# A change to a kernel

A Trainium2 kernel in raw Bass. Each change is traced through the code before it is run; then its result is given, and at the end why.

## The inputs

The reference program's inputs, by name, type and shape:

~~~text
x: float32 [512, 768]
src: int32 [8704]
dst: int32 [8704]
edge_type_3: int32 [8704]
edge_type_4: int32 [8704]
L0_gnn_W1: float32 [768, 6144]
L0_gnn_a_src1: float32 [8, 768]
L0_gnn_a_dst1: float32 [8, 768]
L0_gnn_b1: float32 [6144]
L0_gnn_W2: float32 [6144, 768]
L0_gnn_a_src2: float32 [1, 768]
L0_gnn_a_dst2: float32 [1, 768]
L0_gnn_b2: float32 [768]
L1_gnn_W1: float32 [3, 768, 768]
L1_gnn_q1: float32 [768, 4]
L1_gnn_k1: float32 [768, 4]
L1_gnn_b1: float32 [768]
L1_gnn_W2: float32 [3, 768, 768]
L1_gnn_q2: float32 [768, 1]
L1_gnn_k2: float32 [768, 1]
L1_gnn_b2: float32 [768]
L2_gnn_W1: float32 [4, 768, 768]
L2_gnn_root1: float32 [768, 768]
L2_gnn_b1: float32 [768]
L2_gnn_W2: float32 [4, 768, 768]
L2_gnn_root2: float32 [768, 768]
L2_gnn_b2: float32 [768]
L2_gnn_W3: float32 [4, 768, 768]
L2_gnn_root3: float32 [768, 768]
L2_gnn_b3: float32 [768]
L3_gnn_W1: float32 [768, 768]
L3_gnn_b1: float32 [768]
L3_gnn_W2: float32 [768, 768]
L3_gnn_b2: float32 [768]
~~~

## The kernel

This version passes the check below. Parts that the changes do not touch are left out, as marked.

~~~python
from contextlib import ExitStack
import concourse.bass as bass
import numpy as np
from concourse import mybir
F32 = mybir.dt.float32
F32R = mybir.dt.float32r
BF16 = mybir.dt.bfloat16
F16 = mybir.dt.float16
I16 = mybir.dt.int16
I32 = mybir.dt.int32
ALU = mybir.AluOpType
ACT = mybir.ActivationFunctionType
P = 128
N = 512
D = 768
E = 8704
NB = N // P
KB = D // P
HW = D // 2
HEADS0 = 8
HEADS1 = 4
REL3 = 3
REL4 = 4
CH = E // P
NEG = -1.0e30
# ... lines 26 to 37 left out
def early_loads(nc, ctx):
    early = ctx.enter_context(nc.sbuf_tensor("early", [P, NB * D + 8 * HW], F32))
# ... lines 40 to 44 left out
def split_early(early):
    acc = early[:, 0:NB * D].rearrange("p (m f) -> p m f", m=NB)
# ... lines 47 to 55 left out
def count_and_weigh(nc, shared, x, weights, attn1, bias_rows, counts, masks, flag):
    edges, wkq, hidden_bias = shared["edges"], shared["wkq"], shared["hidden_bias"]
    with ExitStack() as ctx:
        def sb(name, shape, dt):
            return ctx.enter_context(nc.sbuf_tensor(name, shape, dt))
        def sem(name):
            return ctx.enter_context(nc.semaphore(name))
# ... lines 63 to 65 left out
        first = sb("first", [P, CH], F32)
# ... lines 67 to 77 left out
        total = sb("total", [P, NB, N], F32)
# ... lines 79 to 96 left out
        mask = src_hot[:, 4 * NB:8 * NB]
        ps = ctx.enter_context(nc.psum_tensor("count_ps", [P, 2, NB, N], F32))
# ... lines 99 to 145 left out
        def _(sp):
# ... lines 147 to 157 left out
            for done, (slot, half) in enumerate(order):
                if done == 5:
                    acc, w_raw, _ = split_early(early)
# ... lines 161 to 219 left out
        def _(act):
            def copy(dst, src, bias=0.0, scale=1.0):
                return nc.scalar.activation(dst, src, ACT.Copy, bias=bias, scale=scale)
# ... lines 223 to 461 left out
def graph_layers(nc, shared, x, weights, attn0, attn1, attn2, bias_cols, bias_rows, counts, masks, flag, kept, out):
# ... lines 463 to 465 left out
    with ExitStack() as ctx:
        def sb(name, shape, dt):
            return ctx.enter_context(nc.sbuf_tensor(name, shape, dt))
        def sem(name):
            return ctx.enter_context(nc.semaphore(name))
# ... lines 471 to 475 left out
        acc, w_raw, hv = split_early(early)
        multi = sb("multi", [P, NB * D], F32)
        mask = sb("edge_mask", [P, NB, N], BF16)
        xt = sb("xt", [P, 2, N], F32)
        yt = sb("yt", [P, 2, N], F32)
        v_bc = sb("v_bc", [P, N], F32)
        r_den = sb("r_den", [P, N], F32)
# ... lines 483 to 488 left out
        al_part = sb("al_part", [P, 8, NB], F32)
        al = sb("al", [P, 2, 2, NB], F32)
        al1 = sb("al1", [P, 2, REL3, HEADS1, NB], F32)
        kc = sb("kc", [P, HEADS1, NB, 2], F32)
        ks = sb("ks", [P, 2, 2, NB], F32)
        ks1 = sb("ks1", [P, 2, REL3, HEADS1, NB], F32)
        mx = sb("mx", [P, NB], F32)
        mx1 = sb("mx1", [P, REL3, HEADS1, NB], F32)
        uv = sb("uv", [P, 2, NB], F32)
        uv1 = sb("uv1", [P, 2, REL3, HEADS1, NB], F32)
        uvc = sb("uvc", [P, REL3, HEADS1, NB, 4], F32)
        zc = sb("zc", [P, 2, NB], F32)
# ... lines 501 to 506 left out
        rows = [wide[i][:].rearrange("p a (m f) -> p a m f", m=NB) for i in range(3)]
        cols_y = [wide[i][:].rearrange("p a (k n) -> p a k n", k=KB) for i in (2, 1)]
        prob_sets = [prob, cols_x]
        count16 = [multi[:, 1024 * r:1024 * (r + 1)].bitcast(I16).rearrange("p (m n) -> p m n", m=NB) for r in range(3)]
        vec = multi[:, 1024:1024 + 2 * D].rearrange("p (a f) -> p a f", a=2)
        vec4 = multi[:].rearrange("p (a f) -> p a f", a=NB)
        resid = multi[:].rearrange("p (m f) -> p m f", m=NB)
        scale_bc = multi[:, 1024:].rearrange("p (r n) -> p r n", r=REL4)
        y_tiles = [yt[:, 0], yt[:, 1], multi[:, 2560:2560 + N]]
        acc_flat = acc.rearrange("p m f -> p (m f)")
# ... lines 517 to 523 stand in the diff
        pick_f = yt[0:4, 0, 0:2]
        sel_f = xt[:, 1, 0:24]
        yt_row = yt[:].rearrange("p a n -> p (a n)")[:, 0:D]
        b_row = yt[:].rearrange("p a n -> p (a n)")[:, 0:D]
        xt_row = xt[:].rearrange("p a n -> p (a n)")[:, 0:D]
        ps = ctx.enter_context(nc.psum_tensor("ps", [P, 8, N], F32))
# ... lines 530 to 532 left out
        prod_done = sem("prod_done")
        tile_copied = sem("tile_copied")
        rows_ready = sem("rows_ready")
# ... lines 536 to 541 left out
        uv_ready = sem("uv_ready")
        q_ready = sem("q_ready")
        vb_ready = sem("vb_ready")
# ... lines 545 to 549 left out
        den_read = sem("den_read")
        x_pre = sem("x_pre")
        x_exp = sem("x_exp")
        x_mid = sem("x_mid")
        x_hi = sem("x_hi")
        x_lo = sem("x_lo")
        rows_low = sem("rows_low")
# ... lines 557 to 564 left out
        row_done = sem("row_done")
        row_read = sem("row_read")
        turn_done = sem("turn_done")
        turn_hi = sem("turn_hi")
        turn_lo = sem("turn_lo")
        cnt_hi = sem("cnt_hi")
        cnt_lo = sem("cnt_lo")
        edge_done = sem("edge_done")
        y_done = sem("y_done")
# ... lines 574 to 579 stand in the diff
        back_done = sem("back_done")
        back_hi = sem("back_hi")
        back_lo = sem("back_lo")
        var_ready = sem("var_ready")
        sd_ready = sem("sd_ready")
# ... lines 585 to 602 left out
        def _(pool):
# ... lines 604 to 609 left out
            for i, first in enumerate((0, 24, 64, 88)):
                pool.wait_ge(sel_done, i + 1)
                nc.gpsimd.affine_select(out=sel_f, in_=sel_f, compare_op=ALU.not_equal, fill=1.0, base=-first,
# ... lines 613 to 615 left out
            def weights_low(slot, count):
                for p in range(3):
                    pool.wait_ge(w_high, count + (p + 1))
                    low_of(w_pair[:, slot, 1, 2 * p:2 * p + 2, :], w_raw[:, p],
                           w_pair[:, slot, 0, 2 * p:2 * p + 2, :]).then_inc(w_low, 1)
            def relation_low(first_tile, first_pass):
                for r in range(REL3):
                    for u in range(8):
                        n, m = u // 4, u % 4
# ... lines 625 to 631 stand in the diff
                    weights_low(slot, i * 6 + 3 * slot)
            relation_low(64, 34)
            items = relational_items()
            for i, (h, s, c) in enumerate(items):
                pool.wait_ge(x_hi, W_AT + i + 1)
                if c is not None or (i and items[i - 1][2] is not None):
                    pool.wait_ge(x_lo, W_AT + i)
                if c is None:
                    low_of(prob[:, 1, s % 4, :], y_ring[i % 3], prob[:, 0, s % 4, :]).then_inc(x_lo, 1)
                else:
                    f, part = PIECES[2 * h + c]
                    low_of(cols_x[part, 1, f, :], y_ring[i % 3][part], cols_x[part, 0, f, :]).then_inc(x_lo, 1)
            relation_low(88, 40)
            for t in range(REL3 * NB):
# ... lines 646 to 651 stand in the diff
        @block.tensor
        def _(pe):
            def product(j, m, left, free, value, turned=None):
                if free is not None:
                    pe.wait_ge(free, value)
                for k in range(KB):
# ... lines 658 to 661 left out
                    for a, b in ((0, 0), (0, 1), (1, 0)):
                        mm = nc.tensor.matmul(ps[:, m, 0:HW], left[:, a, k, m * P:(m + 1) * P], w_pair[:, slot_of[0], b, k, :],
                                              start=(k == 0 and a + b == 0), stop=(k == KB - 1 and a == 1))
                mm.then_inc(prod_done, 1)
            slot_of = [0]
            def turn_small(table, width):
                for m in range(NB):
                    mm = nc.tensor.transpose(ps[0:width, 6, m * P:(m + 1) * P], table[:, m, :], ident[:])
                mm.then_inc(misc_done, 1)
# ... lines 671 to 676 left out
            def spread_uv():
                nc.tensor.matmul(ps[:, 7, :], pick[:, 0:1].to_broadcast([4, P]), q_rows, start=True, stop=True)
                nc.tensor.matmul(ps[:, 6, :], pick[:, 1:2].to_broadcast([4, P]), q_rows, start=True, stop=True).then_inc(misc_done, 1)
# ... lines 680 to 693 left out
            def head(h, parity, j_rows, j_out, with_next, with_last):
                if with_next:
                    for u in range(8):
# ... lines 697 to 709 left out
                        elif u == 1:
                            pe.wait_ge(q_ready, h * 2 + 1)
# ... lines 712 to 714 left out
                        elif u == 6:
                            pe.wait_ge(uv_ready, h + 1)
                            turn_small(uvc[:, 0, 0], 4)
                        elif u == 7:
                            pe.wait_ge(q_ready, h * 2 + 2)
# ... lines 720 to 723 left out
                pe.wait_ge(vb_ready, h + 1)
# ... lines 725 to 728 left out
                pe.wait_ge(rows_ready, h * 8 + 8)
# ... lines 730 to 737 left out
            def out_product(x_head, j, before, small_of=None):
                pe.wait_ge(x_lo, x_head * 10 + 10)
                for u in range(8):
# ... lines 741 to 746 left out
                    if small_of is not None:
# ... lines 748 to 752 left out
                        elif u == 1:
                            pe.wait_ge(q_ready, h * 2 + 1)
                            spread_source()
                        elif u == 3:
                            pe.wait_ge(uv_ready, h + 1)
                            turn_small(uvc[:, 0, 0], 4)
                            pe.wait_ge(q_ready, h * 2 + 2)
                            spread_uv()
            for u in range(8):
# ... lines 762 to 764 left out
                else:
                    product(1, u % 4, cols_x, tile_copied, u % 4 + 1)
# ... lines 767 to 774 left out
            pe.wait_ge(kc_ready, 9)
            turn_source()
            pe.wait_ge(q_ready, 17)
            spread_source()
            pe.wait_ge(uv_ready, 9)
# ... lines 780 to 786 stand in the diff
                    pe.wait_ge(x_lo, x_base + s + 1)
                    for m in range(NB):
                        for a in range(2):
                            mm = nc.tensor.matmul(ps[:, 5, 2 * m:2 * m + 2], weights_of[:, a, s, m * P:(m + 1) * P], ones[:, 0:2],
                                                  start=(s + m + a == 0), stop=(s + a == NB), skip_group_check=True)
                    if s == NB - 1:
                        mm.then_inc(misc_done, 1)
                    for m in range(NB):
                        for a, b in ((0, 0), (0, 1), (1, 0)):
                            mm = nc.tensor.matmul(ps[:, m, 0:HW], weights_of[:, a, s, m * P:(m + 1) * P], source[:, b, s, 0:HW],
# ... lines 797 to 802 stand in the diff
                        for a, b in ((0, 0), (0, 1), (1, 0)):
                            mm = nc.tensor.matmul(ps[:, m, 0:HW], weights_of[:, a, s, m * P:(m + 1) * P],
                                                  source[:, b, s, HW:D],
                                                  start=(s + a + b == 0), stop=(s == NB - 1 and a == 1))
                    mm.then_inc(row_done, 1)
            pe.wait_ge(rows_split, NB)
            row_sums(rows[0], prob, 80, acc_added, 69, 0)
            turn(KB, ready=0)
            def max_round(kc_count, q_count, part):
                if part == 0:
                    pe.wait_ge(kc_ready, kc_count)
                    turn_source()
                else:
                    pe.wait_ge(q_ready, q_count)
                    spread_source()
# ... lines 818 to 838 left out
            for r in range(REL3):
                for u in range(8):
# ... lines 841 to 856 left out
                    elif t in (20, 22):
                        g = (t - 20) // 2
                        pe.wait_ge(uv_ready, 10)
                        if g:
                            pe.wait_ge(vb_ready, 9 + g)
                        turn_uv(g)
                    elif t in (21, 23):
                        g = (t - 21) // 2
                        pe.wait_ge(q_ready, 19 + g)
                        spread_uv()
            pe.wait_ge(tile_copied, 88)
            pe.wait_ge(rows_low, 24)
            rounds = REL3 * HEADS1
            for g in range(rounds):
# ... lines 871 to 875 left out
                for s in range(NB):
                    if s == 1 and g + 2 < rounds:
                        pe.wait_ge(vb_ready, 11 + g)
                        turn_uv(g + 2)
                    if s == 3 and g + 2 < rounds:
                        pe.wait_ge(q_ready, 21 + g)
                        spread_uv()
                    pe.wait_ge(x_lo, tile_at(h, r * NB + s) + 1)
                    begin, end = r == 0 and s == 0, r == REL3 - 1 and s == NB - 1
                    for a in range(2):
                        nc.tensor.matmul(ps[:, 4 + h % 2, :], ones[:], prob[:, a, s, :], start=(begin and a == 0), stop=(end and a == 1))
                    for c in range(2):
                        f = chunk0 + c
                        for a, b in ((0, 0), (0, 1), (1, 0)):
                            mm = nc.tensor.matmul(ps[:, 2 * (h % 2) + c, :], rows[r][:, a, s, f * P:(f + 1) * P], prob[:, b, s, :],
                                                  start=(begin and a + b == 0), stop=(end and a == 1))
                    mm.then_inc(p_used, 1)
            pe.wait_ge(x_lo, 140)
            for r in range(REL3):
# ... lines 895 to 920 stand in the diff
                for m in range(NB):
                    mm = nc.tensor.transpose(ps[:, SUM_BANK[count % KB], m * P:(m + 1) * P], cols[:, count % KB, m * P:(m + 1) * P], ident[:])
                mm.then_inc(back_done, 1)
            def edge_sums(number, cnt, back=None, scaled=cols_done, first_back=0):
                pe.wait_ge(cnt_lo, cnt)
                for f in range(KB):
# ... lines 927 to 936 left out
                    nc.tensor.matmul(bank, rows[0][:, 0, 0, f * P:(f + 1) * P], prob[:, 0, 0, :], start=True, stop=False)
# ... lines 938 to 963 left out
            def column_product(j, left, begin, end, turned=None, back=None):
                for f in range(KB):
# ... lines 966 to 975 left out
                    mm.then_inc(prod_done, 2 if f % 3 == 2 else 1)
# ... lines 977 to 979 left out
            pe.wait_ge(row_read, 32)
            pe.wait_ge(den_read, 4)
# ... lines 982 to 1021 left out
        def _(act):
            def copy(dst, src):
                return nc.scalar.activation(dst, src, ACT.Copy)
            def split_high(j, slot, wait=True):
                for p in range(3):
                    act.wait_ge(raw_in[p], j * 16 + 16)
                    if p == 0 and wait:
                        act.wait_ge(prod_done, j * 4 - 4)
                    copy(w_pair[:, slot, 0, 2 * p:2 * p + 2, :], w_raw[:, p]).then_inc(w_high, 1)
            def copy_tile(j, m, n, q, dst, first=False, lows=None, dots_done=None):
                act.wait_ge(prod_done, j * 4 + (m + 1))
                if not first:
                    act.wait_ge(rows_ready, q - 1 if dots_done is None else dots_done)
                if lows is not None and lows > 1:
                    act.wait_ge(rows_low, lows - 1)
                copy(hv[:, m % 2], ps[:, m, 0:HW])
                copy(dst[:, 0, m, n * HW:(n + 1) * HW], ps[:, m, 0:HW]).then_inc(tile_copied, 1)
            def copy_rows(count, width):
                act.wait_ge(misc_done, count)
                copy(q_rows[0:width, :], ps[0:width, 6, :]).then_inc(q_ready, 1)
# ... lines 1042 to 1044 left out
            def copy_uv(count, target):
                act.wait_ge(misc_done, count)
                copy(target[0], ps[:, 7, :])
                copy(target[1], ps[:, 6, :]).then_inc(vb_ready, 1)
# ... lines 1049 to 1109 left out
            act.wait_ge(rows_ready, 8)
# ... lines 1111 to 1118 left out
            for m in range(NB):
                act.wait_ge(acc_added, 64 + NB + m + 1)
                copy(rows[0][:, 0, m, :], acc[:, m, :]).then_inc(rows_top, 1)
# ... lines 1122 to 1132 left out
            def keep(layer):
                act.wait_ge(acc_ready, NB * (layer + 1))
                act.dma_start(kept, acc).then_inc(kept_out, 16)
# ... lines 1136 to 1141 left out
            act.dma_start(mask[:], masks[1]).then_inc(mask_in, 16)
# ... lines 1143 to 1145 left out
            act.dma_start(acc_flat[:, 2048:].bitcast(BF16).rearrange("p (m n) -> p m n", m=NB), masks[2]).then_inc(mask2_in, 16)
            for r in range(REL3):
                for u in range(8):
                    n, m = u // 4, u % 4
                    t = 8 * r + u
                    if t == 7:
                        act.wait_ge(max_done, 13)
                        act.dma_start(mask[:], masks[3]).then_inc(mask_in, 16)
                        for i in range(REL3):
                            act.dma_start(count16[i], counts[SLOT3 + i]).then_inc(cnt_in, 16)
# ... lines 1156 to 1158 left out
                    if t == 0:
                        act.wait_ge(alpha_done, 1)
                        copy(alpha[0:48, :], ps[0:48, 6, :]).then_inc(alpha_hi, 1)
# ... lines 1162 to 1174 left out
            def high_item(i):
                if i >= 1:
                    h, s, c = items[i - 1]
                    if c is None:
# ... lines 1179 to 1183 left out
                        if g < REL3 * HEADS1 and s % 4 == 0:
                            if g >= 2:
                                copy_rows(46 + 2 * g, 4)
                        elif g < REL3 * HEADS1 and s % 4 == 1:
                            copy_uv(47 + 2 * g, uv_sets1[g % 2])
                    else:
                        f, part = PIECES[2 * h + c]
                        high(W_AT + i - 1, y_ring[(i - 1) % 3], cols_x[part, 0, f, :], part)
# ... lines 1192 to 1194 left out
                    stage(i)
            act.dma_start(acc[:, 0:2], attn2.partition_broadcast(P)).then_inc(vec_in, 16)
            act.dma_start(mask[:], masks[1]).then_inc(mask_in, 16)
            for r in range(REL3):
                for u in range(8):
# ... lines 1200 to 1227 stand in the diff
            act.dma_start(cnt16, counts[0]).then_inc(cnt_in, 16)
            def count_high(number):
                act.wait_ge(cnt_in, 16 * (4 + number))
                if number > 1:
                    act.wait_ge(edge_done, KB * (number - 1))
                else:
                    act.wait_ge(row_done, 32)
                copy(prob[:, 0], cnt16).then_inc(cnt_hi, 1)
# ... lines 1236 to 1240 left out
            for m in range(NB):
                act.wait_ge(acc_ready, NB + m + 1)
                copy(rows[0][:, 0, m, :], acc[:, m, :]).then_inc(rows_high, 1)
            keep(1)
            load_count(1, counts[1])
            def edge_high(number, dst):
                for f in range(KB):
                    t = number * KB + f
                    act.wait_ge(y_done, t + 1)
                    copy(dst[:, 0, f, :], xt[:, f % 2]).then_inc(y_hi, 1)
            def rows_back(count):
                f = count % KB
                act.wait_ge(back_done, count + 1)
                copy(rows[0][:, 0, :, f * P:(f + 1) * P], ps[:, SUM_BANK[f], :].rearrange("p (m n) -> p m n", m=NB)).then_inc(back_hi, 1)
            def finish_columns(i, j, next_weights, keep_columns):
                for f in range(KB + 1):
                    if f < KB:
                        act.wait_ge(prod_done, 4 * j + (f + 1 + (f + 1) // 3))
# ... lines 1259 to 1296 left out
            nc.scalar.activation(zc[:, 0], ps[:, 7, 0:2 * NB:2], ACT.Sqrt).then_inc(sd_ready, 1)
# ... lines 1298 to 1300 left out
            for m in range(NB):
                act.wait_ge(acc_ready, 2 * NB + m + 1)
                nc.scalar.activation(rows[0][:, 0, m, :], acc[:, m, :], ACT.Copy, scale=zc[:, 1, m:m + 1]).then_inc(rows_high, 1)
# ... lines 1304 to 1312 left out
            for m in range(NB):
                act.wait_ge(acc_ready, 3 * NB + m + 1)
                act.dma_start(out[:, m], acc[:, m, :]).then_inc(out_done, 16)
            act.wait_ge(out_done, 16 * NB)
        @block.vector
        def _(dve):
            base, local = [0], [0]
            def mark(ins):
                local[0] += 1
                ins.then_inc(step, 1)
            def wait_steps():
                dve.wait_ge(step, base[0] + local[0])
            def wait_all_but_one():
                dve.wait_ge(step, base[0] + (local[0] - 1))
            def sub(dst, a, b):
                return nc.vector.tensor_tensor(dst, a, b, ALU.subtract)
            def add(dst, a, b):
                return nc.vector.tensor_tensor(dst, a, b, ALU.add)
            def copy(dst, src):
                return nc.vector.tensor_copy(dst, src)
            def dot(scratch, a, b, start, total):
                return nc.vector.tensor_tensor_reduce(out=scratch, in0=a, in1=b, scale=1.0, scalar=start,
                                                      op0=ALU.mult, op1=ALU.add, accum_out=total)
# ... lines 1336 to 1341 left out
            def split_tile(q, m, n, dst, dots, dotted=None):
                dve.wait_ge(tile_copied, q + 1)
                if dotted is not None:
                    dve.wait_ge(rows_ready, dotted)
                elif not (isinstance(q, int) and q == 0):
                    dve.wait_ge(rows_ready, q)
                tile = hv[:, m % 2]
                part = slice(n * HW, (n + 1) * HW)
                if dst is not None:
                    sub(dst[:, 1, m, part], tile, f32(dst[:, 0, m, part]))
                for v, (vector, total) in enumerate(dots):
                    if v >= 2:
                        wait_all_but_one()
                    if n == 0:
                        ins = dot(yt[:, v % 2, 0:HW], tile, vector[:, part], 0.0, al_part[:, v, m:m + 1])
                    else:
                        ins = dot(yt[:, v % 2, 0:HW], tile, vector[:, part], al_part[:, v, m:m + 1], total[:, m:m + 1])
                    ins.then_inc(rows_ready, 1) if v == len(dots) - 1 else mark(ins)
            def source_columns(term, scaled=None, h=0):
                high, low_part = kc[:, h, :, 0], kc[:, h, :, 1]
                mark(nc.vector.tensor_copy(high.bitcast(F32R), term))
                if scaled is not None:
                    nc.vector.tensor_scalar(scaled[0], term, 1.0 - SLOPE, None, ALU.mult)
                    nc.vector.tensor_scalar(scaled[1], term, SLOPE, None, ALU.mult)
                wait_steps()
                sub(low_part, term, high).then_inc(kc_ready, 1)
            def maxima(misc, total, done, tiles=None, bank=7, spread=misc_done, mask=mask):
                if tiles is not None:
                    dve.wait_ge(x_lo, tiles)
                dve.wait_ge(spread, misc)
                nc.vector.memset(waited[:], 0.0)
                for m in range(NB):
                    ins = nc.vector.tensor_tensor_reduce(out=(xt, yt)[m // 2][:, m % 2], in0=ps[:, bank, :], in1=mask[:, m, :], scale=1.0,
                                                         scalar=-3.0e38, op0=ALU.add, op1=ALU.max, accum_out=total[:, m:m + 1])
                ins.then_inc(max_done, 1)
                dve.wait_ge(max_done, done)
            def leaky(z):
                wait_steps()
                mark(nc.vector.scalar_tensor_tensor(z, z, SLOPE, z, ALU.mult, ALU.max))
                wait_steps()
# ... lines 1382 to 1384 left out
            def u_and_v(target, largest, u, v, parts):
                mark(sub(u, target, largest))
                mark(nc.vector.scalar_tensor_tensor(v, target, SLOPE, largest, ALU.mult, ALU.subtract))
                wait_steps()
                mark(nc.vector.tensor_copy(parts[0].bitcast(F32R), u))
                mark(nc.vector.tensor_copy(parts[2].bitcast(F32R), v))
                wait_steps()
                mark(sub(parts[1], u, parts[0]))
                return sub(parts[3], v, parts[2])
            def exponent(w, slot, source, u, v, first=False):
                if not first:
                    dve.wait_ge(x_mid, w - 1)
                nc.vector.scalar_tensor_tensor(xt[:, slot], u, source, v, ALU.add, ALU.max).then_inc(x_pre, 1)
            def weigh(w, slot, y, count, before=None):
                dve.wait_ge(x_exp, w + 1)
                if before is not None:
                    dve.wait_ge(x_lo, before)
                nc.vector.scalar_tensor_tensor(y, xt[:, slot], 1.0, count, ALU.min, ALU.mult).then_inc(x_mid, 1)
# ... lines 1403 to 1438 left out
            def product_tile(j, u, into_first=False):
# ... lines 1440 to 1442 left out
                if into_first:
                    copy(acc[:, m, part], ps[:, m, 0:HW]).then_inc(acc_added, 1)
                else:
                    add(acc[:, m, part], acc[:, m, part], ps[:, m, 0:HW]).then_inc(acc_added, 1)
            def prob_slot(h, parity, s, with_last=True):
                if s < NB:
                    exponent(h * 10 + s, s % 2, ks[:, parity, 0, s:s + 1], ps[:, 7, :], v_bc[:], first=not with_last and s < 2)
                if 1 <= s <= NB:
                    weigh(h * 10 + (s - 1), (s - 1) % 2, y_tiles[(s - 1) % 2], count16[0][:, s - 1, :],
                          before=None if not with_last and s <= 2 else h * 10 + (s - 2))
                if s >= 2:
                    low(h * 10 + (s - 2), y_tiles[s % 2], prob[:, 1, s - 2, :], prob[:, 0, s - 2, :])
            def small_uv(h, parity, first=False):
# ... lines 1456 to 1460 left out
                u_and_v(target, mx[:], uv[:, 0], uv[:, 1], [uvc[:, 0, 0, :, i] for i in range(4)]).then_inc(uv_ready, 1)
            def head(h, parity, j_rows, j_out, with_next, with_last):
                if with_next:
# ... lines 1464 to 1466 left out
                    for u in range(8):
                        rows_tile(h + 1, 1 - parity, u)
                        if u == 2:
                            dve.wait_ge(rows_ready, h * 8 + 11)
                            small_uv(h, parity, first=not with_last)
                    dve.wait_ge(rows_ready, h * 8 + 16)
# ... lines 1473 to 1476 left out
                dve.wait_ge(vb_ready, h + 1)
# ... lines 1478 to 1497 left out
            dve.wait_ge(rows_ready, 8)
# ... lines 1499 to 1522 left out
            def rows_rest(m):
                dve.wait_ge(rows_top, m + 1)
                sub(rows[0][:, 1, m, :], acc[:, m, :], f32(rows[0][:, 0, m, :])).then_inc(rows_split, 1)
# ... lines 1526 to 1531 left out
            dve.wait_ge(vb_ready, 9)
            for s in range(NB + 2):
                prob_slot(8, 0, s)
            def read_denominators(misc, first):
                dve.wait_ge(misc_done, misc)
                bank = ps[:, 5, 0:2 * NB:2]
                if first:
# ... lines 1539 to 1553 stand in the diff
                for m in range(NB):
                    ins = add(resid[:, m, :], resid[:, m, :], b_row)
                    ins.then_inc(b_used, 1) if m == NB - 1 else mark(ins)
                dve.wait_ge(b_used, B_ROW_AT[layer])
            def invert_denominators(reads):
                dve.wait_ge(den_read, reads)
                mark(nc.vector.tensor_scalar(zc[:, 0], zc[:, 0], EPS_SOFTMAX, None, ALU.add))
                wait_steps()
                mark(nc.vector.reciprocal(zc[:, 1], zc[:, 0]))
                wait_steps()
            def count_low(number):
                dve.wait_ge(cnt_hi, number)
                sub(prob[:, 1], cnt16, f32(prob[:, 0])).then_inc(cnt_lo, 1)
            def norm(layer, tile, meanwhile=None):
# ... lines 1568 to 1575 left out
                nc.vector.tensor_scalar(stat[:, :, 1], stat[:, :, 1], EPS_NORM, None, ALU.add).then_inc(var_ready, 1)
# ... lines 1577 to 1579 left out
                mark(nc.vector.reciprocal(sd[:, 1], sd[:, 0]))
                wait_steps()
                for m in range(NB):
                    nc.vector.tensor_scalar(acc[:, m, :], acc[:, m, :], stat[:, m, 0:1], sd[:, 1, m:m + 1],
                                            ALU.subtract, ALU.mult).then_inc(acc_ready, 1)
            def attention_rows(u):
                n, m = u // 4, u % 4
                part = slice(n * HW, (n + 1) * HW)
                dve.wait_ge(row_done, u + 1)
                nc.vector.scalar_tensor_tensor(acc[:, m, part], ps[:, m, 0:HW], zc[:, 1, m:m + 1], resid[:, m, part],
                                               ALU.mult, ALU.add).then_inc(row_read, 1)
                dve.wait_ge(row_read, u + 1)
            def relation_rows(u):
# ... lines 1593 to 1599 stand in the diff
                wait_steps()
            dve.wait_ge(x_lo, 84)
            add_bias_to_residual(0)
            read_denominators(45, True)
            invert_denominators(1)
# ... lines 1605 to 1607 left out
            def relation_uv(heads):
                span = slice(0, heads)
                z, target = mx1[:, :, span], al1[:, 1, :, span]
                mark(add(z, z, target))
                leaky(z)
                mark(nc.vector.tensor_tensor(mx1[:, 0, span], mx1[:, 0, span], mx1[:, 1, span], ALU.max))
                wait_steps()
                mark(nc.vector.tensor_tensor(mx1[:, 0, span], mx1[:, 0, span], mx1[:, 2, span], ALU.max))
                wait_steps()
                without_edges(mx1[:, 0, span])
                for r in range(REL3):
                    ins = u_and_v(target[:, r], mx1[:, 0, span], uv1[:, 0, r, span], uv1[:, 1, r, span],
                                  [uvc[:, r, span, :, i] for i in range(4)])
                    ins.then_inc(uv_ready, 1) if r == REL3 - 1 else mark(ins)
# ... lines 1622 to 1626 left out
            sub(alpha[64:112, :], ps[0:48, 6, :], f32(alpha[0:48, :])).then_inc(alpha_lo, 1)
# ... lines 1628 to 1645 left out
            dve.wait_ge(rows_low, 24)
            def start(i):
                h, s, c = items[i]
                if c is None:
                    if s % 4 == 0:
                        dve.wait_ge(vb_ready, 10 + 3 * h + s // 4)
                    exponent(W_AT + i, i % 2, ks1[:, 0, s // 4, h, s % 4:s % 4 + 1], *uv_sets1[(3 * h + s // 4) % 2])
                else:
# ... lines 1654 to 1658 left out
                    elu_start(48 + 2 * h + c, i % 2, y_ring[i % 3], ps[:, 2 * (h % 2) + c, :],
                              b_cols[part, HEADS0 * KB + f:HEADS0 * KB + f + 1], W_AT + i - 2, part)
            def middle(i):
                h, s, c = items[i]
                if c is None:
                    weigh(W_AT + i, i % 2, y_ring[i % 3], count16[s // 4][:, s % 4, :], before=W_AT + i - 2)
                else:
                    elu_end(W_AT + i, i % 2, y_ring[i % 3], PIECES[2 * h + c][1])
            for i in range(len(items) + 1):
                result_tile = i < len(items) and items[i][2] is not None
                if i < len(items) and not result_tile:
                    start(i)
                if i >= 1:
# ... lines 1672 to 1710 stand in the diff
            for m in range(NB):
                dve.wait_ge(rows_high, m + 1)
                sub(rows[0][:, 1, m, :], acc[:, m, :], f32(rows[0][:, 0, m, :])).then_inc(rows_split, 1)
            def edge_tiles(number, scale, dst):
                for f in range(KB + 1):
                    t = number * KB + f
                    if f < KB:
# ... lines 1718 to 1720 left out
                        nc.vector.tensor_tensor(xt[:, f % 2], ps[:, 4 + f % 2, :], scale, ALU.mult).then_inc(y_done, 1)
                    if f >= 1:
                        dve.wait_ge(y_hi, t)
                        sub(dst[:, 1, f - 1, :], xt[:, (f - 1) % 2], f32(dst[:, 0, f - 1, :])).then_inc(y_lo, 1)
            def rows_back(count):
# ... lines 1726 to 1728 left out
                sub(rows[0][:, 1, :, part], ps[:, SUM_BANK[f], :].rearrange("p (m n) -> p m n", m=NB),
                    f32(rows[0][:, 0, :, part])).then_inc(back_lo, 1)
            def finish_columns(i, keep_columns):
                for f in range(KB + 1):
                    if f < KB:
                        dve.wait_ge(cols_done, KB * i + f + 1)
                        if keep_columns:
                            sub(cols_x[:, 1, f, :], cols[:, f, :], f32(cols_x[:, 0, f, :])).then_inc(turn_lo, 1)
                        else:
                            nc.vector.tensor_tensor(cols[:, f, :], cols[:, f, :], v_bc[:], ALU.mult).then_inc(cols_scaled, 1)
# ... lines 1739 to 1741 left out
            for layer in range(3):
                for r in range(REL4):
# ... lines 1744 to 1755 left out
                    else:
                        dve.wait_ge(cnt_in, 16 * 17)
                        for m in range(NB):
                            ins = add(cnt16[:, m, m * P:(m + 1) * P], cnt16[:, m, m * P:(m + 1) * P], ident[:])
                        ins.then_inc(diag_added, 1)
# ... lines 1761 to 1772 left out
            nc.vector.reciprocal(v_bc[:], v_bc[:]).then_inc(scale_ready, 1)
# ... lines 1774 to 1782 left out
            def gcn_tile(u, onto):
                n, m = u // 4, u % 4
                part = slice(n * HW, (n + 1) * HW)
                dve.wait_ge(prod_done, 76 * 4 + (u + 1))
                add(acc[:, m, part], ps[:, m, 0:HW], onto[:, m, part]).then_inc(acc_added, 1)
                dve.wait_ge(acc_added, added + u + 1)
            dve.wait_ge(scale_ready, 5)
            for m in range(NB):
                dve.wait_ge(rows_high, NB + m + 1)
                nc.vector.scalar_tensor_tensor(rows[0][:, 1, m, :], acc[:, m, :], zc[:, 1, m:m + 1], f32(rows[0][:, 0, m, :]),
                                               ALU.mult, ALU.subtract).then_inc(rows_split, 1)
# ... lines 1794 to 1840 left out
~~~

## The check

Each version is built for the chip and then run in the instruction-level simulator with its race detector on. The run must end, and the outputs must be finite and agree with the reference within bounds. A version can fail by a data race, a semaphore race, a deadlock, NaN or inf, wrong values, a read of memory that it has not written, or a refusal by the build. The simulator fills memory that was never written with NaN and refuses most reads of bytes that still belong to an earlier tile.

## Change 1, to the kernel above

~~~diff
--- before.py
+++ after.py
@@ -517,7 +517,7 @@
         cols = acc_flat.rearrange("p (k n) -> p k n", k=KB)
         mask2 = acc_flat[:, 2048:].bitcast(BF16).rearrange("p (m n) -> p m n", m=NB)
         uv_sets1 = [(acc_flat[:, 1024 * i:1024 * i + N], acc_flat[:, 1024 * i + N:1024 * (i + 1)]) for i in range(2)]
-        uv_sets2 = [(r_den[:], v_bc[:]), tuple(mask[:, 2 * i:2 * i + 2, :].rearrange("p m n -> p (m n)").bitcast(F32) for i in range(2))]
+        uv_sets2 = [(r_den[:], v_bc[:]), (acc_flat[:, 2 * D:2 * D + N], acc_flat[:, 2 * D + N:2 * D + 2 * N])]
         y_ring = [yt[:, 0], yt[:, 1], hv.rearrange("p a n -> p (a n)")[:, 0:N]]
         cnt16 = mask[:].bitcast(I16)
         ones_f = xt[:, 0, 0:P]
@@ -574,6 +574,8 @@
         y_hi = sem("y_hi")
         y_lo = sem("y_lo")
         scale_ready = sem("scale_ready")
+        fade_in = sem("fade_in")
+        fade = sem("fade")
         deg_read = sem("deg_read")
         cols_done = sem("cols_done")
         cols_scaled = sem("cols_scaled")
@@ -625,7 +627,7 @@
                         part = slice(n * HW, (n + 1) * HW)
                         pool.wait_ge(tile_copied, first_tile + 8 * r + u + 1)
                         low_of(rows[r][:, 1, m, part], hv[:, m % 2], rows[r][:, 0, m, part]).then_inc(rows_low, 1)
-                        if m == 3:
+                        if m == 3 and first_pass + 2 * r + n < 45:
                             weights_low(n, 3 * (first_pass + 2 * r + n))
             with pool.Fori(0, 17) as i:
                 for slot in range(2):
@@ -646,6 +648,8 @@
                 r, s = t // NB, t % NB
                 pool.wait_ge(x_hi, 140 + t + 1)
                 low_of(prob_sets[r % 2][:, 1, s, :], y_ring[t % 3], prob_sets[r % 2][:, 0, s, :]).then_inc(x_lo, 1)
+                if t == 2 * NB - 1:
+                    weights_low(1, 3 * 45)
             with pool.Fori(23, PASSES // 2) as i:
                 for slot in range(2):
                     weights_low(slot, i * 6 + 3 * slot)
@@ -780,7 +784,7 @@
             turn_small(uvc[:, 0, 0], 4)
             pe.wait_ge(q_ready, 18)
             spread_uv()
-            def row_sums(source, weights_of, x_base, first_sem, first_value, units):
+            def row_sums(source, weights_of, x_base, first_sem, first_value, units, small=()):
                 for m in range(NB):
                     pe.wait_ge(first_sem, first_value + m)
                 for s in range(NB):
@@ -797,6 +801,8 @@
                                                   start=(s + a + b == 0), stop=(s == NB - 1 and a == 1), skip_group_check=True)
                         if s == NB - 1:
                             mm.then_inc(row_done, 1)
+                    if s in small:
+                        small[s]()
                 for m in range(NB):
                     pe.wait_ge(row_read, units + m + 1)
                     for s in range(NB):
@@ -895,26 +901,44 @@
                 for u in range(8):
                     n, m = u // 4, u % 4
                     slot_of[0] = n
+                    if r or n:
+                        pe.wait_ge(rows_ready, 64 + 8 * r + 4 * n - 4 + m + 1)
                     if r == 0 and n == 0:
                         product(38, m, cols_x, agg_read, 56)
                     else:
                         product(38 + 2 * r + n, m, cols_x, tile_copied, 88 + 8 * r + 4 * n - 4 + m + 1)
                     if r and u in (1, 2):
                         max_round(9 + r, 30 + r, u - 1)
-            for part in range(2):
-                max_round(12, 33, part)
-            pe.wait_ge(uv_ready, 11)
-            for r in range(REL3):
-                if r:
-                    pe.wait_ge(vb_ready, 21 + r)
-                turn_small(uvc[:, r, 0], 4)
-                pe.wait_ge(q_ready, 34 + r)
+                    if r == 2 and u == 5:
+                        pe.wait_ge(uv_ready, 11)
+                        turn_small(uvc[:, 0, 0], 4)
+                    elif r == 2 and u == 6:
+                        pe.wait_ge(q_ready, 33)
+                        spread_uv()
+                    elif r == 2 and u == 7:
+                        pe.wait_ge(vb_ready, 22)
+                        turn_small(uvc[:, 1, 0], 4)
+                        pe.wait_ge(q_ready, 34)
+                        spread_uv()
+            def last_source():
+                pe.wait_ge(vb_ready, 23)
+                max_round(12, 35, 0)
+            def spread_last_source():
+                max_round(12, 35, 1)
+            def turn_last_uv():
+                pe.wait_ge(uv_ready, 12)
+                turn_small(uvc[:, 2, 0], 4)
+            def spread_last_uv():
+                pe.wait_ge(q_ready, 36)
                 spread_uv()
+            pe.wait_ge(rows_low, 32)
+            pe.wait_ge(rows_ready, 88)
+            row_sums(rows[0], prob_sets[0], 140, tile_copied, 109, 8, {2: last_source, 3: spread_last_source})
+            pe.wait_ge(den_read, 2)
+            pe.wait_ge(rows_low, 40)
+            row_sums(rows[1], prob_sets[1], 144, row_read, 13, 16, {1: turn_last_uv, 2: spread_last_uv})
+            pe.wait_ge(den_read, 3)
             pe.wait_ge(rows_low, 48)
-            row_sums(rows[0], prob_sets[0], 140, tile_copied, 109, 8)
-            pe.wait_ge(den_read, 2)
-            row_sums(rows[1], prob_sets[1], 144, row_read, 13, 16)
-            pe.wait_ge(den_read, 3)
             row_sums(rows[2], prob_sets[0], 148, row_read, 21, 24)
             def turn_back(ready, count):
                 pe.wait_ge(ready, count + 1)
@@ -1200,28 +1224,35 @@
                     n, m = u // 4, u % 4
                     if r and u == 2:
                         copy_rows(69 + 2 * r - 1, 2)
-                    copy_tile(38 + 2 * r + n, m, n, 88 + 8 * r + u, rows[r], lows=24 + 8 * r + u, dots_done=64 + 8 * r + u - 1)
-                    if m == 3:
+                    copy_tile(38 + 2 * r + n, m, n, 88 + 8 * r + u, rows[r], first=True, lows=24 + 8 * r + u)
+                    if m == 3 and 2 * r + n < 5:
                         split_high(40 + 2 * r + n, n)
                     if r and u == 7:
                         act.wait_ge(max_done, 21 + r)
                         act.dma_start(mask[:], masks[1 + r]).then_inc(mask_in, 16)
-            copy_rows(74, 2)
-            for r in range(2):
-                copy_rows(76 + 2 * r, 4)
-                copy_uv(77 + 2 * r, uv_sets2[r])
-            copy_rows(80, 4)
-            for r in range(REL3):
-                if r == 1:
-                    act.wait_ge(x_mid, 144)
-                    copy_uv(81, uv_sets2[0])
-                if r == 2:
-                    act.wait_ge(row_done, 16)
+                    if r == 2 and u == 5:
+                        copy_rows(74, 4)
+                    elif r == 2 and u == 6:
+                        copy_uv(75, uv_sets2[0])
+            copy_rows(76, 4)
+            def exponentials(r):
                 for s in range(NB + 1):
                     if s < NB:
                         exponential(140 + 4 * r + s, s % 2, ks1[:, 1, r, 0, s:s + 1])
                     if s >= 1:
                         high(140 + 4 * r + s - 1, y_ring[(4 * r + s - 1) % 3], prob_sets[r % 2][:, 0, s - 1, :])
+            exponentials(0)
+            copy_uv(77, uv_sets2[1])
+            act.wait_ge(prod_done, 4 * 44)
+            exponentials(1)
+            copy_rows(78, 2)
+            split_high(45, 1)
+            act.wait_ge(fade_in, 1)
+            nc.scalar.activation(mx1[:, 1, 0], mx1[:, 1, 0], ACT.Exp).then_inc(fade, 1)
+            copy_rows(81, 4)
+            copy_uv(82, uv_sets2[0])
+            act.wait_ge(row_done, 16)
+            exponentials(2)
             act.wait_ge(x_lo, 152)
             act.dma_start(b_row, bias_rows[1:2].partition_broadcast(P)).then_inc(b_in, 16)
             act.dma_start(resid, kept).then_inc(res_in, 16)
@@ -1539,15 +1570,6 @@
                     copy(zc[:, 0], bank).then_inc(den_read, 1)
                 else:
                     add(zc[:, 0], zc[:, 0], bank).then_inc(den_read, 1)
-            def read_rows(done, first):
-                for u in range(8):
-                    n, m = u // 4, u % 4
-                    part = slice(n * HW, (n + 1) * HW)
-                    dve.wait_ge(row_done, done + u + 1)
-                    if first:
-                        copy(acc[:, m, part], ps[:, m, 0:HW]).then_inc(row_read, 1)
-                    else:
-                        add(acc[:, m, part], acc[:, m, part], ps[:, m, 0:HW]).then_inc(row_read, 1)
             def add_bias_to_residual(layer):
                 dve.wait_ge(res_in, 16 * (2 + layer))
                 dve.wait_ge(b_in, 16 * B_ROW_AT[layer])
@@ -1593,7 +1615,8 @@
                 n, m = u // 4, u % 4
                 part = slice(n * HW, (n + 1) * HW)
                 dve.wait_ge(row_done, 24 + u + 1)
-                add(acc[:, m, part], acc[:, m, part], ps[:, m, 0:HW]).then_inc(row_read, 1)
+                nc.vector.scalar_tensor_tensor(acc[:, m, part], acc[:, m, part], mx1[:, 1, 0, m:m + 1], ps[:, m, 0:HW],
+                                               ALU.mult, ALU.add).then_inc(row_read, 1)
                 dve.wait_ge(row_read, 24 + u + 1)
                 mark(nc.vector.scalar_tensor_tensor(acc[:, m, part], acc[:, m, part], zc[:, 1, m:m + 1], resid[:, m, part],
                                                     ALU.mult, ALU.add))
@@ -1672,39 +1695,85 @@
                     middle(i - 1)
                 if result_tile:
                     start(i)
+            def product_dots(r, u):
+                n, m = u // 4, u % 4
+                part = slice(n * HW, (n + 1) * HW)
+                dve.wait_ge(tile_copied, 88 + 8 * r + u + 1)
+                dve.wait_ge(rows_ready, 64 + 8 * r + u)
+                for v in range(2):
+                    total = al1[:, v, r, 0, m:m + 1]
+                    start = 0.0 if n == 0 else al_part[:, v, m:m + 1]
+                    ins = dot(yt[:, v, 0:HW], ps[:, m, 0:HW], acc[:, v, part], start, al_part[:, v, m:m + 1] if n == 0 else total)
+                    ins.then_inc(rows_ready, 1) if v else mark(ins)
+                wait_steps()
+            def relation_logits(r, misc, done, tiles):
+                maxima(misc, mx1[:, r, 0], done, tiles)
+                mark(add(mx1[:, r, 0], mx1[:, r, 0], al1[:, 1, r, 0]))
+                leaky(mx1[:, r, 0])
+            def relation_parts(r, largest):
+                return u_and_v(al1[:, 1, r, 0], largest, uv1[:, 0, r, 0], uv1[:, 1, r, 0], [uvc[:, r, 0, :, i] for i in range(4)])
+            def greatest(r):
+                mark(nc.vector.tensor_tensor(mx1[:, r, 0], mx1[:, r - 1, 0], mx1[:, r, 0], ALU.max))
+                wait_steps()
+                mark(nc.vector.scalar_tensor_tensor(mx[:], mx1[:, r, 0], 0.01 * NEG, mx1[:, r, 0], ALU.is_gt, ALU.mult))
+                wait_steps()
+            def probabilities(r):
+                dve.wait_ge(vb_ready, 22 + r)
+                w0 = 140 + 4 * r
+                for s in range(NB + 1):
+                    if s < NB:
+                        exponent(w0 + s, s % 2, ks1[:, 0, r, 0, s:s + 1], *uv_sets2[r % 2])
+                    if 1 <= s <= NB:
+                        if r == 0 and s == 3:
+                            dve.wait_ge(rows_low, 48)
+                        weigh(w0 + s - 1, (s - 1) % 2, y_ring[(4 * r + s - 1) % 3], count16[r][:, s - 1, :], before=w0 + s - 3)
+            def read_rows(r, units):
+                for u in units:
+                    n, m = u // 4, u % 4
+                    part = slice(n * HW, (n + 1) * HW)
+                    dve.wait_ge(row_done, 8 + 8 * r + u + 1)
+                    if r == 0:
+                        copy(acc[:, m, part], ps[:, m, 0:HW]).then_inc(row_read, 1)
+                    else:
+                        add(acc[:, m, part], acc[:, m, part], ps[:, m, 0:HW]).then_inc(row_read, 1)
             dve.wait_ge(vec_in, 160)
             for r in range(REL3):
                 for u in range(8):
                     if r and u == 0:
                         dve.wait_ge(mask_in, 16 * (3 + r))
                         source_columns(al1[:, 0, r - 1, 0])
-                    split_tile(88 + 8 * r + u, u % 4, u // 4, None, [(acc[:, v], al1[:, v, r, 0]) for v in range(2)],
-                               dotted=64 + 8 * r + u)
+                    product_dots(r, u)
                     if r and u == 2:
                         dve.wait_ge(rows_ready, 64 + 8 * r + u + 1)
-                        maxima(70 + 2 * (r - 1) + 1, mx1[:, r - 1, 0], 21 + r, 140)
+                        relation_logits(r - 1, 70 + 2 * (r - 1) + 1, 21 + r, 140)
+                        if r == 2:
+                            greatest(1)
+                            mark(relation_parts(0, mx[:]))
+                            relation_parts(1, mx[:]).then_inc(uv_ready, 1)
                 dve.wait_ge(rows_ready, 72 + 8 * r)
                 scale_sources(r, 1)
+            source_columns(al1[:, 0, 2, 0])
+            probabilities(0)
+            probabilities(1)
+            read_denominators(79, True)
+            read_rows(0, range(NB))
             dve.wait_ge(mask_in, 16 * 6)
-            source_columns(al1[:, 0, 2, 0])
-            maxima(75, mx1[:, 2, 0], 24, 140)
-            relation_uv(1)
-            dve.wait_ge(rows_low, 48)
-            for r in range(REL3):
-                dve.wait_ge(vb_ready, 22 + r)
-                w0 = 140 + 4 * r
-                for s in range(NB + 1):
-                    if s < NB:
-                        exponent(w0 + s, s % 2, ks1[:, 0, r, 0, s:s + 1], *uv_sets2[r % 2])
-                    if 1 <= s <= NB:
-                        weigh(w0 + s - 1, (s - 1) % 2, y_ring[(4 * r + s - 1) % 3], count16[r][:, s - 1, :], before=w0 + s - 3)
-                if r:
-                    read_denominators((82, 83)[r - 1], r == 1)
-                    if r == 2:
-                        dve.wait_ge(row_read, 16)
-                    read_rows(8 * r, r == 1)
+            relation_logits(2, 80, 24, 148)
+            read_rows(0, range(NB, 8))
+            greatest(2)
+            sub(mx1[:, 1, 0], mx1[:, 1, 0], mx[:]).then_inc(fade_in, 1)
+            relation_parts(2, mx[:]).then_inc(uv_ready, 1)
+            read_denominators(83, False)
+            dve.wait_ge(row_read, 16)
+            read_rows(1, range(NB))
+            probabilities(2)
+            read_rows(1, range(NB, 8))
             dve.wait_ge(row_read, 24)
             add_bias_to_residual(1)
+            dve.wait_ge(fade, 1)
+            dve.wait_ge(den_read, 3)
+            mark(nc.vector.tensor_tensor(zc[:, 0], zc[:, 0], mx1[:, 1, 0], ALU.mult))
+            wait_steps()
             read_denominators(84, False)
             invert_denominators(4)
             norm(1, relation_rows, meanwhile=lambda: count_low(1))
~~~

### Trace

1. The hunks, in order.
- `uv_sets2[1]` moves from `mask` to `acc_flat` columns 1536 to 2559.
- Semaphores `fade_in` and `fade` are added.
- Pool: `weights_low` for pass 45 moves behind t = 7 of the final loop.
- PE: `row_sums` gains `small`. The products gain `rows_ready` waits. The uv turns move into r = 2, u = 5..7, and the last source and uv work moves into the row sums.
- ACT: `copy_tile` drops its dots wait. `split_high(45, 1)`, row copies and uv copies move, and an Exp on `mx1[:, 1, 0]` is added.
- DVE: dots read PSUM. The softmax maximum is taken for relations 0 and 1, then rescaled for relation 2. `read_rows` is split, and `relation_rows` and `zc` take the fade factor.

2. Does `misc_done` still match? At r = 2, u = 1 and 2, the source turn and spread give 72 and 73. Turn u = 5 gives 74, spread u = 6 gives 75, turn and spread u = 7 give 76 and 77. In `row_sums(rows[0])`, s = 2 gives 78. At s = 3 the denominator matmul gives 79 before `small[3]` gives 80. In `rows[1]`, s = 1 gives 81, s = 2 gives 82 and the denominators 83. `rows[2]` gives 84. Consumers use 74, 75, 76, 77, 78, 79, 80, 81, 82, 83 and 84 in those roles.

3. The reply counters: `copy_rows` 74, 76, 78 and 81 raise `q_ready` to 33, 34, 35 and 36, the values PE waits for. `copy_uv` 75, 77 and 82 raise `vb_ready` to 22, 23 and 24, matching `22 + r`. `uv_ready` becomes 11 after parts 0 and 1, and 12 after part 2. `kc_ready` 12 comes from `source_columns(al1[:, 0, 2, 0])`.

4. Can PE overwrite a bank that DVE still dots? DVE reads `ps[:, m, 0:HW]` after `tile_copied, 88 + 8 * r + u + 1`, so ACT has left that bank. PE's next write of bank m waits `64 + 8 * r + 4 * n - 4 + m + 1`. For r = 0, n = 1, m = 0 that is 65, the dots of u = 0. For r = 1, n = 0, m = 3 it is 72, u = 7 of r = 0. For r = 2, n = 1, m = 3 it is 84, u = 3. Only the v = 1 dot raises `rows_ready`, but it is the last reader on a FIFO engine. Before the row sums PE waits `rows_ready, 88`. The bank is closed. The operands are one PSUM tensor and one SBUF tensor, which the Trainium skill's PSUM page allows for VectorE.

5. Same-engine hazards in `product_dots`: at u = 4 the partials `al_part[:, v]` are read. The v = 0 partial is covered by `wait_steps()`, the v = 1 partial by `dve.wait_ge(rows_ready, 64 + 8 * r + u)`. The `yt` scratch is covered by the same two waits. Its first use follows a tile whose product came after `pe.wait_ge(x_lo, 140)`, so older ring readers have finished.

6. ACT now writes `hv` without a dots wait. Who still reads it? DVE no longer does. Pool does, and `rows_low, lows - 1` is 24 + 8r + u - 1, exactly the low part of tile u - 2, which used the same half. Later `y_ring[2]` lies in `hv`. DVE first writes it at s = 3 of `probabilities(0)`, behind `rows_low, 48`.

7. Does r = 2 form a cycle? PE u = 5 waits `uv_ready, 11`. DVE raises it after the dots of u = 2 and after misc 73. PE issued 73 at u = 2, with ACT's `copy_rows(72, 2)` standing before its `copy_tile` of u = 2. PE u = 6 waits q 33, given by ACT after copying u = 5. PE u = 7 waits vb 22, given after ACT's u = 6, and q 34 after its u = 7. All producers are behind work already issued, so no cycle forms.

8. Is the new uv storage free? Columns 1536 to 2559 begin after `acc[:, 0:2]`, which holds attn2 in 0 to 1535. The older `uv_sets1` and `mask2` uses come before `x_lo` 140, which `relation_logits` awaits before `uv_ready` 11. `copy_uv(77, ...)` follows that. `read_rows(0, range(NB))` overwrites these columns, but it follows `probabilities(1)`. Its last `weigh` waits `x_exp` 148, which follows the last exponent. The mask is no longer uv storage. Masks[3] is loaded after `max_done` 23 and awaited by `mask_in, 16 * 6`. The later count load into `cnt16` follows ACT's wait for `x_lo` 152, beyond that last mask read.

9. The long interleave. PE `small[2]` needs vb 23, given by ACT after `exponentials(0)`. `small[3]` needs q 35, given after `exponentials(1)`, which needs DVE's `probabilities(1)`, Pool and PE's earlier products (`prod_done, 4 * 44`). DVE places both ahead of its wait on misc 79. Then `row_done` 9..12 exist before `small[3]`, so `read_rows(0, range(NB))` runs. Misc 80 arrives and `relation_logits(2, 80, 24, 148)` proceeds. PE's second halves wait `row_read` 9..12, already supplied. `row_sums(rows[1])` waits `row_read` 13..16, supplied before `fade_in`. Its s = 1 and s = 2 hooks need uv 12 and q 36; ACT reaches `copy_rows(81, 4)` after `fade_in`. DVE's wait on misc 83 follows both. `probabilities(2)` waits vb 24 from misc 82. This closes as well.

10. Banks 6 and 7: `last_source` waits vb 23, after ACT read both. `spread_last_uv` writes bank 7 after uv 12, later than the maxima. `q_rows` is rewritten at 78 after misc 77, and at 81 after spread 80. `prob` is rewritten in `exponentials(2)` after `row_done, 16`, all of the first row sums. `cols_x` is rewritten after `prod_done, 4 * 44`, meaning products 0..43.

11. Does the deferred weight pass strand Pool? `relation_low` finishes pass 44 and `rows_low` 48. ACT gives x_hi 148 before `split_high(45, 1)`, so Pool passes t = 7 and then finds w_high. The `split_high` threshold is 4 * 45 - 4 = 176, already met. `exponentials(2)` comes later, so t = 8 follows too. The order of `w_high` and `w_low` counts stays 44, 45, 46. The SP load lines are left out; the printed side releases pass 44 early.

12. Rescaling. Numerators and denominators of r = 0 and 1 use `mx` from `greatest(1)`. The factor is exp(old raw maximum - new `mx`). With edges in both it is the right ratio. With no edge in 0 and 1 the raw value is about SLOPE times -1e30, the old sums are zero through the counts, and the Exp gives 0. With no new edge it is 1. With none at all it is 0 times 0. `relation_rows` multiplies `acc` once, and `zc[:, 0]` is multiplied once, after `den_read, 3` and before the third sum. Nothing grows to inf.

13. Order of those bytes: `sub(...).then_inc(fade_in, 1)` precedes the in-place Exp, and DVE waits `fade, 1`. `greatest(2)` ends in `wait_steps()`. The second `zc` addition is ordered after the first through PE's `den_read, 2` wait and misc 83. For `acc`, `row_read, 16` and `row_read, 24` separate the rounds. The `weigh` bound at r = 2, t = 8 is x_lo 146, freeing t = 5; maxima scratch in `xt` and `yt` is behind x_lo 148 and `max_done` 24.

14. Forecast: no fault survives. The riskiest new access is DVE's direct dot from PSUM while PE refills the banks, closed by `pe.wait_ge(rows_ready, 64 + 8 * r + 4 * n - 4 + m + 1)`. The next is the reuse of `acc_flat` for the second uv set, closed by DVE order and the `x_exp` wait in `weigh`. The remaining doubt lies in left-out SP lines. The version should pass.

Verdict before the run: it passes the check (chance of passing: 84 in 100).

### Result

The version passed the check. It also gave the right result on a Trainium2 chip.

## Why change 1 passed

A near version failed with a data race:

~~~text
RaceCondition: Single-core race (core 0)
WRITE(yt) without proper synchronization with prior op WRITE(yt) which is DVE instruction #1615, but this WRITE is only synchronized with DVE instructions through #1614.
Prior Instruction I-14956 : DVE TENSOR_TENSOR_REDUCE out=[dt.float32@yt_set+512:[[1024, 128], [1, 384]], dt.float32@al_part_set+6:[[32, 128], [1, 1]]] in=[dt.float32@ps_set+1024:[[4096, 128], [1, 384]], dt.float32@early_set+768:[[6144, 128], [1, 384]], 0, 1] isa_opcode=174 verify=True op_name=TENSOR_TENSOR_REDUCE rd1_en=True subdim=0 shape=CustomDveShape.TTSS imm2=0.0 row=1 perf_max=0 stateful=False 
[cut]
~~~

From that version to this one:

~~~diff
--- before.py
+++ after.py
@@ -628,5 +628,5 @@
                         pool.wait_ge(tile_copied, first_tile + 8 * r + u + 1)
                         low_of(rows[r][:, 1, m, part], hv[:, m % 2], rows[r][:, 0, m, part]).then_inc(rows_low, 1)
-                        if m == 3:
+                        if m == 3 and first_pass + 2 * r + n < 45:
                             weights_low(n, 3 * (first_pass + 2 * r + n))
             with pool.Fori(0, 17) as i:
@@ -649,4 +649,6 @@
                 pool.wait_ge(x_hi, 140 + t + 1)
                 low_of(prob_sets[r % 2][:, 1, s, :], y_ring[t % 3], prob_sets[r % 2][:, 0, s, :]).then_inc(x_lo, 1)
+                if t == 2 * NB - 1:
+                    weights_low(1, 3 * 45)
             with pool.Fori(23, PASSES // 2) as i:
                 for slot in range(2):
@@ -1705,6 +1707,6 @@
                     ins.then_inc(rows_ready, 1) if v else mark(ins)
                 wait_steps()
-            def relation_logits(r, misc, done):
-                maxima(misc, mx1[:, r, 0], done, 140)
+            def relation_logits(r, misc, done, tiles):
+                maxima(misc, mx1[:, r, 0], done, tiles)
                 mark(add(mx1[:, r, 0], mx1[:, r, 0], al1[:, 1, r, 0]))
                 leaky(mx1[:, r, 0])
@@ -1743,9 +1745,11 @@
                     product_dots(r, u)
                     if r and u == 2:
-                        relation_logits(r - 1, 70 + 2 * (r - 1) + 1, 21 + r)
+                        dve.wait_ge(rows_ready, 64 + 8 * r + u + 1)
+                        relation_logits(r - 1, 70 + 2 * (r - 1) + 1, 21 + r, 140)
                         if r == 2:
                             greatest(1)
                             mark(relation_parts(0, mx[:]))
                             relation_parts(1, mx[:]).then_inc(uv_ready, 1)
+                dve.wait_ge(rows_ready, 72 + 8 * r)
                 scale_sources(r, 1)
             source_columns(al1[:, 0, 2, 0])
@@ -1755,5 +1759,5 @@
             read_rows(0, range(NB))
             dve.wait_ge(mask_in, 16 * 6)
-            relation_logits(2, 80, 24)
+            relation_logits(2, 80, 24, 148)
             read_rows(0, range(NB, 8))
             greatest(2)
~~~

The closest danger is the scratch in `yt`. At u = 2, `product_dots` writes `yt[:, 1, 0:HW]` with its v = 1 dot, and that dot raises `rows_ready`, not `step`. The `wait_steps()` that ends the function therefore covers only the v = 0 dot. Next, `relation_logits` calls `maxima`, whose m = 3 reduction writes `yt[:, 1]`. The passing version puts `dve.wait_ge(rows_ready, 64 + 8 * r + u + 1)` in between: 75 for r = 1, 83 for r = 2, exactly that dot's count.

The near version lacks this wait. Its message fits: DVE #1615 writes `yt_set+512` over 384 columns and `al_part_set+6`, which is v = 1, m = 2, and reads `ps_set+1024` (bank 2) and `early_set+768` (`acc[:, 1]`, n = 0). Synchronization reaches only #1614, likely the v = 0 dot. The second writer is not printed; it is likely the m = 3 reduction of `maxima`, and the message does not tell r = 1 from r = 2.

The deciding rule comes from the message: program order on the Vector queue does not order two overlapping writes for the checker. The Trainium skill's Vector page warns of same-engine reads after writes without a semaphore; it does not state this write-write case.

The trace in hindsight. The forecast was right. The place where the near version broke was left open, though. Step 5 closes the `yt` scratch only between successive dots and against older ring readers, and step 13 speaks of the maxima scratch only for the last call, with x_lo 148 and `max_done` 24. Neither quotes the added `rows_ready` wait between the u = 2 dots and `relation_logits`. Step 14 ranks the PSUM refill as riskiest; that closes by its waits 65, 72 and 84, which recount correctly. The semaphore counts of steps 2, 3, 9 and 11 also recount. Step 11's weight pass rests partly on left-out SP lines, and the pass settles that doubt for the simulator, as the correct chip run does for the result there.

To carry over. When a Vector helper's last instruction raises a different semaphore from the one its closing wait watches, check that a wait that covers that instruction (here the one on that other semaphore) or an explicit drain stands before the next Vector write to the same scratch. Do this for each call placed between the helper's repetitions, not only for the helper against itself.
